# A change to a kernel

A Trainium2 kernel in raw Bass. Each change is traced through the code before it is run; then its result is given, and at the end why.

## The inputs

From the reference program:

~~~python
kernel_name = 'mk_cond_resid_d4_seqx_r2_62f061'
~~~

The reference program's inputs, by name, type and shape:

~~~text
x: float32 [2, 2048, 512]
cond_1024: float32 [2, 512]
L0_cond_Wx: float32 [512, 512]
L0_cond_Wh: float32 [512, 512]
L0_cond_b: float32 [512]
L2_cond_W_ih: float32 [512, 512]
L2_cond_W_hh: float32 [512, 512]
L2_cond_b_ih: float32 [512]
L2_cond_b_hh: float32 [512]
L3_cond_Wz: float32 [1024, 512]
L3_cond_bz: float32 [512]
L3_cond_Wr: float32 [1024, 512]
L3_cond_br: float32 [512]
L3_cond_Wh: float32 [1024, 512]
L3_cond_bh: float32 [512]
L3_cond_Wp: float32 [512, 512]
L3_cond_bp: float32 [512]
~~~

## The kernel

This version passes the check below.

~~~python
import concourse.bass as bass
from concourse import mybir
from contextlib import ExitStack
B, T, D = 2, 2048, 512
P = 128
QUAD = 32
NJ = P // QUAD
KT = D // P
STEPS = QUAD // B
ROWS = STEPS * B
CHUNKS = T // STEPS
PROP = 4
LAG = 2
GROUPS = STEPS // PROP
HALF = STEPS // 2
PARTS = 3
def cond_resid_kernel(nc, xT, condT, w_rnn_x, w_rnn_h, b_rnn, w_ih, w_hh, b_ih, b_hh,
                      w_rc_x, w_z_x, w_r_h, w_z_h, w_c_h, b_rcz, w_p, b_p, rnn_spill, gates_spill, out):
    fp32, bf16 = mybir.dt.float32, mybir.dt.bfloat16
    ALU = mybir.AluOpType
    ACT = mybir.ActivationFunctionType
    ctx = ExitStack()
    with ctx:
        def sb(name, *free, dtype=fp32):
            return ctx.enter_context(nc.sbuf_tensor(name, [P, *free], dtype))[:]
        def sem(name):
            return ctx.enter_context(nc.semaphore(name))
        rnn_x = sb("rnn_x", KT, D)
        rnn_h = sb("rnn_h", KT, NJ, P)
        rnn_h_parts = sb("rnn_h_parts", KT, NJ, PARTS, P, dtype=bf16)
        ih = sb("ih", KT, D)
        hh = sb("hh", KT, D)
        rc_x = sb("rc_x", KT, NJ, 2 * P)
        z_x = sb("z_x", KT, D)
        r_h = sb("r_h", KT, D)
        z_h = sb("z_h", KT, D)
        c_h = sb("c_h", KT, D)
        prop_w = sb("prop_w", KT, D)
        bias_ih = sb("bias_ih", KT)
        bias_hh = sb("bias_hh", KT)
        bias_rnn = sb("bias_rnn", P)
        bias_rcz = sb("bias_rcz", 3, P)
        bias_p = sb("bias_p", P)
        zeros = sb("zeros", QUAD)
        cond = sb("cond", KT, B)
        ones = sb("ones", QUAD)
        x_next = sb("x_next", KT, ROWS)
        x_mid = sb("x_mid", KT, ROWS)
        rnn_hist = sb("rnn_hist", KT, ROWS)
        rnn_rows = sb("rnn_rows", P)
        gates_rows = sb("gates_rows", 3, P)
        rnn_seeds = sb("rnn_seeds", STEPS, PARTS, P)
        gates_seeds = sb("gates_seeds", STEPS, 3, P)
        x1 = sb("x1", KT, ROWS)
        qx = sb("qx", KT, ROWS)
        qx_half = sb("qx_half", 2, ROWS)
        qx_sum = sb("qx_sum", ROWS)
        logit = sb("logit", ROWS)
        top = sb("top", STEPS)
        shifted = sb("shifted", ROWS)
        expd = sb("expd", ROWS)
        denom = sb("denom", STEPS)
        inv = sb("inv", STEPS)
        weight = sb("weight", ROWS)
        weight1 = sb("weight1", ROWS)
        x2 = sb("x2", KT, ROWS)
        mid_T = sb("mid_T", KT, ROWS)
        mid_pre = sb("mid_pre", KT, ROWS)
        mid_tanh = sb("mid_tanh", KT, ROWS)
        x3_new = sb("x3_new", KT, ROWS)
        x3 = sb("x3", KT, ROWS)
        y = sb("y", KT, ROWS)
        h_term = sb("h_term", KT, B)
        h_term_a = sb("h_term_a", KT, B)
        h_term_T = sb("h_term_T", KT, QUAD)
        l_parts = sb("l_parts", KT, PARTS, B, dtype=bf16)
        l_rest = sb("l_rest", KT, B)
        l_T = sb("l_T", PARTS * P)
        l_pre = sb("l_pre", KT, B)
        r_tanh, z_tanh = sb("r_tanh", KT, B), sb("z_tanh", KT, B)
        h_half = sb("h_half", KT, B)
        rh = sb("rh", KT, B)
        one_less_z = sb("one_less_z", KT, B)
        h_prop = sb("h_prop", KT, B)
        scan_mul = sb("scan_mul", KT, B, 2)
        scan_add = sb("scan_add", KT, B, 2)
        gru_hist = sb("gru_hist", STEPS, KT, B, 2)
        def bank(name):
            return ctx.enter_context(nc.psum_tensor(name, [P, 512], fp32))
        ps_r, ps_z, ps_c, ps_l, ps_p, ps_logit, ps_mid, ps_proj = (
            bank(n) for n in ("ps_r", "ps_z", "ps_c", "ps_l", "ps_p", "ps_logit", "ps_mid", "ps_proj"))
        r_T, z_T, c_T, p_T = (ps[:, P:2 * P].rearrange("p (k r) -> p k r", k=KT) for ps in (ps_r, ps_z, ps_c, ps_p))
        loaded_rnn, loaded_ih, loaded_gru = sem("loaded_rnn"), sem("loaded_ih"), sem("loaded_gru")
        x_next_loaded, x_mid_loaded, stored = sem("x_next_loaded"), sem("x_mid_loaded"), sem("stored")
        banks_clear, banks_open, ones_set, states_set = sem("banks_clear"), sem("banks_open"), sem("ones_set"), sem("states_set")
        h_term_product, h_term_T_done = sem("h_term_product"), sem("h_term_T_done")
        h_term_a_done, h_term_ready = sem("h_term_a_done"), sem("h_term_ready")
        l_seeded, l_product, l_T_done, l_pre_done, l_tanh_done = (
            sem(n) for n in ("l_seeded", "l_product", "l_T_done", "l_pre_done", "l_tanh_done"))
        l_high_done, l_rest_done, l_middle_done, l_ready = (sem(n) for n in ("l_high_done", "l_rest_done", "l_middle_done", "l_ready"))
        weight_parts = sem("weight_parts")
        r_seeded, r_product, r_T_done, r_tanh_done = (sem(n) for n in ("r_seeded", "r_product", "r_T_done", "r_tanh_done"))
        z_seeded, z_product, z_T_done, z_tanh_done = (sem(n) for n in ("z_seeded", "z_product", "z_T_done", "z_tanh_done"))
        c_seeded, c_product, c_T_done, c_tanh_done = (sem(n) for n in ("c_seeded", "c_product", "c_T_done", "c_tanh_done"))
        h_half_done, rh_ready, z_done, one_less_z_done, kept_done, h_ready = (
            sem(n) for n in ("h_half_done", "rh_ready", "z_done", "one_less_z_done", "kept_done", "h_ready"))
        p_seeded, p_product, p_T_done, p_ready = (sem(n) for n in ("p_seeded", "p_product", "p_T_done", "p_ready"))
        x1_done, qx_done, qx_half_done, qx_sum_done = (sem(n) for n in ("x1_done", "qx_done", "qx_half_done", "qx_sum_done"))
        logit_product, logit_done, top_done, shifted_done = (sem(n) for n in ("logit_product", "logit_done", "top_done", "shifted_done"))
        expd_done, denom_done, inv_done, weight_done = (sem(n) for n in ("expd_done", "denom_done", "inv_done", "weight_done"))
        weight1_done, x2_done, mid_product, mid_T_done = (sem(n) for n in ("weight1_done", "x2_done", "mid_product", "mid_T_done"))
        mid_pre_done, mid_tanh_done, x3_new_done, rc_in_product = (sem(n) for n in ("mid_pre_done", "mid_tanh_done", "x3_new_done", "rc_in_product"))
        rc_rows_done, z_in_product, z_rows_done = (sem(n) for n in ("rc_rows_done", "z_in_product", "z_rows_done"))
        rnn_in_product, rnn_rows_done = sem("rnn_in_product"), sem("rnn_rows_done")
        rnn_spilled, gates_spilled, seeds_clear = sem("rnn_spilled"), sem("gates_spilled"), sem("seeds_clear")
        rnn_fetched = [sem("rnn_fetched_0"), sem("rnn_fetched_1")]
        gates_fetched = [sem("gates_fetched_0"), sem("gates_fetched_1")]
        y_ready, x3_ready = sem("y_ready"), sem("x3_ready")
        def after(engine, semaphore, count):
            if not isinstance(count, int) or count > 0:
                engine.wait_ge(semaphore, count)
        def parts(i):
            if not isinstance(i, int):
                return True, True, True, True
            return i < CHUNKS, 1 <= i <= CHUNKS, LAG <= i, i + 2 < CHUNKS
        def next_rnn(i):
            return not isinstance(i, int) or i + 1 < CHUNKS
        def next_gru(i):
            return not isinstance(i, int) or LAG <= i + 1 < CHUNKS + LAG
        def last_step(i, u):
            return isinstance(i, int) and i == CHUNKS + LAG - 1 and u == STEPS - 1
        def all_iterations(engine, iteration):
            for i in range(LAG + 1):
                iteration(i)
            with engine.Fori(LAG + 1, CHUNKS - 2) as i:
                iteration(i)
            for i in range(CHUNKS - 2, CHUNKS + LAG):
                iteration(i)
        block = ctx.enter_context(nc.Block())
        @block.sync
        def _(sp):
            sp.dma_start(x_next[:, :, :], xT[0, :, :, :]).then_inc(x_next_loaded, 16)
            for tile, dram in ((rnn_x, w_rnn_x), (bias_rnn, b_rnn), (cond, condT), (rnn_h.rearrange("p k j n -> p k (j n)"), w_rnn_h)):
                sp.dma_start(tile, dram).then_inc(loaded_rnn, 16)
            sp.dma_start(x_mid[:, :, :], xT[0, :, :, :]).then_inc(x_mid_loaded, 16)
            for tile, dram in ((hh, w_hh), (bias_ih, b_ih), (bias_hh, b_hh), (ih, w_ih)):
                sp.dma_start(tile, dram).then_inc(loaded_ih, 16)
            def spill_rnn(chunk):
                sp.wait_ge(rnn_rows_done, chunk + 1)
                for half in range(2):
                    after(sp, rnn_fetched[half], 16 * B * chunk)
                sp.dma_start(rnn_spill, rnn_rows[:, :]).then_inc(rnn_spilled, 16)
            def fetch_rnn(chunk, half):
                steps = slice(HALF * half, HALF * (half + 1))
                sp.wait_ge(rnn_spilled, 16 * (chunk + 1))
                after(sp, l_seeded, STEPS * chunk - STEPS + HALF * (half + 1))
                for b in range(B):
                    sp.dma_start(rnn_seeds[b:P:QUAD, steps, 0, :], rnn_spill.rearrange("(j t b) n -> j t b n", j=NJ, b=B)[:, steps, b, :])\
                      .then_inc(rnn_fetched[half], 16)
            def fetch_gates(chunk, half):
                steps = slice(HALF * half, HALF * (half + 1))
                sp.wait_ge(gates_spilled, 16 * (chunk + 1))
                for seeded in (r_seeded, z_seeded, c_seeded):
                    after(sp, seeded, STEPS * chunk - STEPS + HALF * (half + 1))
                for b in range(B):
                    sp.dma_start(gates_seeds[b:P:QUAD, steps, :, :],
                                 gates_spill.rearrange("(j t b) g n -> j t b g n", j=NJ, b=B)[:, steps, b, :, :])\
                      .then_inc(gates_fetched[half], 16)
            sp.wait_ge(rnn_in_product, 1)
            sp.dma_start(x_next[:, :, :], xT[1, :, :, :]).then_inc(x_next_loaded, 16)
            sp.wait_ge(seeds_clear, 3)
            spill_rnn(0)
            fetch_rnn(0, 0)
            fetch_rnn(0, 1)
            for tile, dram in ((rc_x, w_rc_x), (z_x, w_z_x), (bias_rcz, b_rcz), (bias_p, b_p), (r_h, w_r_h), (z_h, w_z_h),
                               (c_h, w_c_h), (prop_w, w_p)):
                sp.dma_start(tile, dram).then_inc(loaded_gru, 16)
            def iteration(i):
                rnn, mid, gru, proj = parts(i)
                if proj:
                    sp.wait_ge(rnn_in_product, i + 2)
                    sp.dma_start(x_next[:, :, :], xT[i + 2, :, :, :]).then_inc(x_next_loaded, 16)
                if mid and (not isinstance(i, int) or i < CHUNKS):
                    sp.wait_ge(x1_done, i)
                    sp.dma_start(x_mid[:, :, :], xT[i, :, :, :]).then_inc(x_mid_loaded, 16)
                if next_rnn(i):
                    spill_rnn(i + 1)
                    fetch_rnn(i + 1, 0)
                if mid:
                    sp.wait_ge(rc_rows_done, i)
                    sp.wait_ge(z_rows_done, i)
                    for half in range(2):
                        after(sp, gates_fetched[half], 16 * B * (i - 1))
                    sp.dma_start(gates_spill, gates_rows[:, :, :]).then_inc(gates_spilled, 16)
                    fetch_gates(i - 1, 0)
                    fetch_gates(i - 1, 1)
                if next_rnn(i):
                    fetch_rnn(i + 1, 1)
                if gru:
                    sp.wait_ge(y_ready, i - LAG + 1)
                    sp.dma_start(out[i - LAG, :, :, :], y[:, :, :]).then_inc(stored, 16)
            all_iterations(sp, iteration)
            sp.wait_ge(stored, 16 * CHUNKS)
        @block.gpsimd
        def _(pool):
            tt = nc.gpsimd.tensor_tensor
            nc.gpsimd.memset(ones[:, :], 1.0).then_inc(ones_set, 1)
            nc.gpsimd.memset(rnn_seeds[:, :, :, :], 0.0).then_inc(seeds_clear, 1)
            nc.gpsimd.memset(gates_seeds[:, :, :, :], 0.0).then_inc(seeds_clear, 1)
            nc.gpsimd.memset(zeros[:, :], 0.0).then_inc(seeds_clear, 1)
            pool.wait_ge(loaded_rnn, 16 * 4)
            pool.wait_ge(loaded_ih, 16 * 4)
            pool.wait_ge(h_term_T_done, 1)
            tt(h_term_a[:, :, :], h_term_T[:, :, 0:B], bias_hh[:, :].unsqueeze(2).to_broadcast([P, KT, B]), ALU.add).then_inc(h_term_a_done, 1)
            pool.wait_ge(h_term_a_done, 1)
            tt(h_term[:, :, :], h_term_a[:, :, :], bias_ih[:, :].unsqueeze(2).to_broadcast([P, KT, B]), ALU.add).then_inc(h_term_ready, 1)
            pool.wait_ge(h_term_ready, 1)
            def by_time(tile):
                return tile.rearrange("p k (t b) -> p k t b", b=B)
            def iteration(i):
                rnn, mid, gru, proj = parts(i)
                if mid:
                    pool.wait_ge(l_tanh_done, STEPS * i)
                    pool.wait_ge(x_mid_loaded, 16 * i)
                    tt(x1[:, :, :], x_mid[:, :, :], rnn_hist[:, :, :], ALU.add).then_inc(x1_done, 1)
                    pool.wait_ge(x1_done, i)
                    for k in range(KT):
                        last = tt(qx[:, k, :].rearrange("p (t b) -> p t b", b=B), x1[:, k, :].rearrange("p (t b) -> p t b", b=B),
                                  cond[:, k, :].unsqueeze(1).to_broadcast([P, STEPS, B]), ALU.mult)
                    last.then_inc(qx_done, 1)
                    pool.wait_ge(qx_done, i)
                    tt(qx_half[:, :, :], qx[:, 0:2, :], qx[:, 2:4, :], ALU.add).then_inc(qx_half_done, 1)
                    pool.wait_ge(qx_half_done, i)
                    tt(qx_sum[:, :], qx_half[:, 0, :], qx_half[:, 1, :], ALU.add).then_inc(qx_sum_done, 1)
                    pool.wait_ge(top_done, i)
                    pair = logit[:, :].rearrange("p (t b) -> p t b", b=B)
                    tt(shifted[:, :].rearrange("p (t b) -> p t b", b=B), pair, top[:, :].unsqueeze(2).to_broadcast([P, STEPS, B]),
                       ALU.subtract).then_inc(shifted_done, 1)
                    pool.wait_ge(expd_done, i)
                    epair = expd[:, :].rearrange("p (t b) -> p t b", b=B)
                    tt(denom[:, :], epair[:, :, 0], epair[:, :, 1], ALU.add).then_inc(denom_done, 1)
                    pool.wait_ge(inv_done, i)
                    tt(weight[:, :].rearrange("p (t b) -> p t b", b=B), epair, inv[:, :].unsqueeze(2).to_broadcast([P, STEPS, B]),
                       ALU.mult).then_inc(weight_done, 1)
                    pool.wait_ge(weight_done, i)
                    tt(weight1[:, :], weight[:, :], ones[:, :], ALU.add).then_inc(weight1_done, 1)
                    pool.wait_ge(weight1_done, i)
                    tt(x2[:, :, :], x1[:, :, :], weight1[:, :].unsqueeze(1).to_broadcast([P, KT, ROWS]), ALU.mult).then_inc(x2_done, 1)
                    pool.wait_ge(mid_T_done, i)
                    for k in range(KT):
                        last = tt(mid_pre[:, k, :].rearrange("p (t b) -> p t b", b=B), mid_T[:, k, :].rearrange("p (t b) -> p t b", b=B),
                                  h_term[:, k, :].unsqueeze(1).to_broadcast([P, STEPS, B]), ALU.add)
                    last.then_inc(mid_pre_done, 1)
                    pool.wait_ge(mid_tanh_done, i)
                    tt(x3_new[:, :, :], x2[:, :, :], mid_tanh[:, :, :], ALU.add).then_inc(x3_new_done, 1)
                if gru:
                    pool.wait_ge(h_ready, STEPS * (i - LAG + 1))
                    after(pool, stored, 16 * (i - LAG))
                    for k in range(KT):
                        last = tt(y[:, k, :].rearrange("p (t b) -> p t b", b=B), x3[:, k, :].rearrange("p (t b) -> p t b", b=B),
                                  gru_hist[:, :, k, :, 1], ALU.add)
                    last.then_inc(y_ready, 1)
                    pool.wait_ge(y_ready, i - LAG + 1)
                if mid:
                    tt(x3[:, :, :], x2[:, :, :], mid_tanh[:, :, :], ALU.add).then_inc(x3_ready, 1)
                    pool.wait_ge(x3_ready, i)
            all_iterations(pool, iteration)
        @block.tensor
        def _(pe):
            def product(psum, rows, stationary, weights, width=P, tiles=range(KT)):
                for k in tiles:
                    for j in range(NJ):
                        last = nc.tensor.matmul(psum[QUAD * j:QUAD * j + rows, 0:width], stationary(k), weights(k, j),
                                                start=(k == 0), stop=(k == KT - 1))
                return last
            def seeded_product(psum, stationary, w):
                for k in range(KT):
                    for j in range(NJ):
                        last = nc.tensor.matmul(psum[QUAD * j:QUAD * j + B, 0:P], stationary(k), w[:, k, P * j:P * (j + 1)],
                                                start=False, stop=(k == KT - 1), skip_group_check=True)
                return last
            def rnn_product():
                for k in range(KT):
                    for j in range(NJ):
                        last = nc.tensor.matmul(ps_l[QUAD * j:QUAD * j + PARTS * B, 0:PARTS * P],
                                                l_parts[:, k, :, :].rearrange("p q b -> p (q b)"),
                                                rnn_h_parts[:, k, j, :, :].rearrange("p q n -> p (q n)"),
                                                start=False, stop=(k == KT - 1), skip_group_check=True)
                return last
            def open_bank(psum, width=P):
                for j in range(NJ):
                    last = nc.tensor.matmul(psum[QUAD * j:QUAD * (j + 1), 0:width], zeros[:, :], rnn_x[:, 0, 0:width], start=True, stop=True)
                return last
            def columns(w):
                return lambda k, j: w[:, k, P * j:P * (j + 1)]
            def project_rnn_input(chunk, tiles=range(KT)):
                if tiles[0] == 0:
                    pe.wait_ge(x_next_loaded, 16 * (chunk + 1))
                    after(pe, rnn_rows_done, chunk)
                last = product(ps_proj, ROWS, lambda k: x_next[:, k, :], columns(rnn_x), tiles=tiles)
                if tiles[-1] == KT - 1:
                    last.then_inc(rnn_in_product, 1)
            pe.wait_ge(banks_clear, 1)
            pe.wait_ge(loaded_rnn, 16 * 4)
            project_rnn_input(0)
            pe.wait_ge(seeds_clear, 3)
            open_bank(ps_l, PARTS * P).then_inc(banks_open, 1)
            for psum in (ps_p, ps_r, ps_z, ps_c):
                open_bank(psum).then_inc(banks_open, 1)
            project_rnn_input(1)
            pe.wait_ge(loaded_ih, 16 * 4)
            product(ps_mid, B, lambda k: cond[:, k, :], columns(hh)).then_inc(h_term_product, 1)
            pe.wait_ge(states_set, 2)
            pe.wait_ge(weight_parts, 2 * PARTS - 1)
            pe.wait_ge(ones_set, 1)
            MID = {3: (0, 1, 2), 4: (3,)}
            RC_IN = {7: (0, 1), 11: (2, 3)}
            Z_IN = {8: (0,), 9: (1,), 10: (2,), 12: (3,)}
            RNN_IN = {13: (0,), 14: (1,), 15: (2, 3)}
            def iteration(i):
                rnn, mid, gru, proj = parts(i)
                if isinstance(i, int) and i == 1:
                    pe.wait_ge(loaded_gru, 16 * 8)
                for u in range(STEPS):
                    t_rnn = STEPS * i + u
                    t_gru = STEPS * (i - LAG) + u
                    props = GROUPS * (i - LAG) + u // PROP
                    if gru:
                        if u % PROP == 0:
                            pe.wait_ge(p_ready, props)
                            state = lambda k: h_prop[:, k, :]
                        else:
                            pe.wait_ge(h_ready, t_gru)
                            state = lambda k: gru_hist[:, u - 1, k, :, 1]
                        pe.wait_ge(r_seeded, t_gru + 1)
                        seeded_product(ps_r, state, r_h).then_inc(r_product, 1)
                        pe.wait_ge(z_seeded, t_gru + 1)
                        seeded_product(ps_z, state, z_h).then_inc(z_product, 1)
                        pe.wait_ge(c_seeded, t_gru + 1)
                        pe.wait_ge(rh_ready, t_gru + 1)
                        seeded_product(ps_c, lambda k: rh[:, k, :], c_h).then_inc(c_product, 1)
                    if rnn:
                        after(pe, l_ready, t_rnn)
                        pe.wait_ge(l_seeded, t_rnn + 1)
                        rnn_product().then_inc(l_product, 1)
                    if mid and u == 1:
                        pe.wait_ge(qx_sum_done, i)
                        for j in range(NJ):
                            last = nc.tensor.matmul(ps_logit[QUAD * j:QUAD * (j + 1), 0:ROWS], ones[:, :], qx_sum[:, :], start=True, stop=True)
                        last.then_inc(logit_product, 1)
                    if u % PROP == PROP - 1:
                        if gru and not last_step(i, u):
                            pe.wait_ge(h_ready, t_gru + 1)
                            pe.wait_ge(p_seeded, props + 1)
                            seeded_product(ps_p, lambda k: gru_hist[:, u, k, :, 1], prop_w).then_inc(p_product, 1)
                    if mid and u in MID:
                        if 0 in MID[u]:
                            pe.wait_ge(x2_done, i)
                        last = product(ps_mid, ROWS, lambda k: x2[:, k, :], columns(ih), tiles=MID[u])
                        if KT - 1 in MID[u]:
                            last.then_inc(mid_product, 1)
                    if mid and u in RC_IN:
                        if 0 in RC_IN[u]:
                            pe.wait_ge(x3_new_done, i)
                        last = product(ps_mid, ROWS, lambda k: x3_new[:, k, :], lambda k, j: rc_x[:, k, j, :], 2 * P, RC_IN[u])
                        if KT - 1 in RC_IN[u]:
                            last.then_inc(rc_in_product, 1)
                    if mid and u in Z_IN:
                        if 0 in Z_IN[u]:
                            pe.wait_ge(rnn_rows_done, i + 2 if not isinstance(i, int) else min(i + 2, CHUNKS))
                        last = product(ps_proj, ROWS, lambda k: x3_new[:, k, :], columns(z_x), tiles=Z_IN[u])
                        if KT - 1 in Z_IN[u]:
                            last.then_inc(z_in_product, 1)
                    if proj and u in RNN_IN:
                        if 0 in RNN_IN[u] and mid:
                            pe.wait_ge(z_rows_done, i)
                        project_rnn_input(i + 2, RNN_IN[u])
            all_iterations(pe, iteration)
        @block.vector
        def _(dve):
            tt = nc.vector.tensor_tensor
            for psum in (ps_r, ps_z, ps_c, ps_l, ps_p, ps_logit, ps_mid, ps_proj):
                last = nc.vector.memset(psum[:, :], 0.0)
            last.then_inc(banks_clear, 1)
            nc.vector.memset(scan_mul[:, :, :, :], 0.0).then_inc(banks_clear, 1)
            dve.wait_ge(banks_clear, 2)
            def transposed(tile, psum):
                return nc.vector.transpose(tile, psum[:, 0:P])
            def flat(tile):
                return tile.rearrange("p k r -> p (k r)")
            def rnn_input_rows(chunk):
                dve.wait_ge(rnn_in_product, chunk + 1)
                after(dve, rnn_spilled, 16 * chunk)
                tt(rnn_rows[:, :], ps_proj[:, 0:P], bias_rnn[:, :], ALU.add).then_inc(rnn_rows_done, 1)
            dve.wait_ge(loaded_rnn, 16 * 4)
            rnn_input_rows(0)
            nc.vector.tensor_copy(h_prop[:, :, :], cond[:, :, :]).then_inc(states_set, 1)
            nc.vector.tensor_copy(l_parts[:, :, 0, :], cond[:, :, :]).then_inc(l_high_done, 1)
            dve.wait_ge(l_high_done, 1)
            tt(l_rest[:, :, :], cond[:, :, :], l_parts[:, :, 0, :], ALU.subtract).then_inc(l_rest_done, 1)
            dve.wait_ge(l_rest_done, 1)
            nc.vector.tensor_copy(l_parts[:, :, 1, :], l_rest[:, :, :]).then_inc(l_middle_done, 1)
            dve.wait_ge(l_middle_done, 1)
            tt(l_parts[:, :, 2, :], l_rest[:, :, :], l_parts[:, :, 1, :], ALU.subtract).then_inc(states_set, 1)
            for part in range(PARTS):
                nc.vector.tensor_copy(rnn_h_parts[:, :, :, part, :], rnn_h[:, :, :, :]).then_inc(weight_parts, 1)
                if part < PARTS - 1:
                    dve.wait_ge(weight_parts, 2 * part + 1)
                    tt(rnn_h[:, :, :, :], rnn_h[:, :, :, :], rnn_h_parts[:, :, :, part, :], ALU.subtract).then_inc(weight_parts, 1)
                    dve.wait_ge(weight_parts, 2 * part + 2)
            dve.wait_ge(h_term_product, 1)
            transposed(flat(h_term_T[:, :, :]), ps_mid).then_inc(h_term_T_done, 1)
            rnn_input_rows(1)
            dve.wait_ge(states_set, 2)
            def rnn_T(i, u):
                dve.wait_ge(l_product, STEPS * i + u + 1)
                nc.vector.transpose(l_T[:, :], ps_l[:, 0:PARTS * P]).then_inc(l_T_done, 1)
                dve.wait_ge(l_T_done, STEPS * i + u + 1)
                nc.vector.tensor_reduce(l_pre[:, :, :], l_T.rearrange("p (w k r) -> p k r w", w=PARTS, k=KT)[:, :, 0:PARTS * B, :]
                                        .rearrange("p k (q b) w -> p k b w q", b=B), mybir.AxisListType.XY, ALU.add).then_inc(l_pre_done, 1)
            def rnn_rest(i, u):
                t = STEPS * i + u + 2
                dve.wait_ge(l_tanh_done, t - 1)
                dve.wait_ge(l_high_done, t)
                tt(l_rest[:, :, :], rnn_hist[:, :, B * u:B * (u + 1)], l_parts[:, :, 0, :], ALU.subtract).then_inc(l_rest_done, 1)
            def rnn_middle(i, u):
                dve.wait_ge(l_rest_done, STEPS * i + u + 2)
                nc.vector.tensor_copy(l_parts[:, :, 1, :], l_rest[:, :, :]).then_inc(l_middle_done, 1)
            def rnn_low(i, u):
                dve.wait_ge(l_middle_done, STEPS * i + u + 2)
                tt(l_parts[:, :, 2, :], l_rest[:, :, :], l_parts[:, :, 1, :], ALU.subtract).then_inc(l_ready, 1)
            def iteration(i):
                rnn, mid, gru, proj = parts(i)
                for u in range(STEPS):
                    t = STEPS * (i - LAG) + u
                    props = GROUPS * (i - LAG) + u // PROP
                    if gru:
                        if u % PROP == 0:
                            after(dve, p_ready, props)
                            state = h_prop[:, :, :]
                        else:
                            dve.wait_ge(h_ready, t)
                            state = gru_hist[:, u - 1, :, :, 1]
                        nc.vector.tensor_scalar(h_half[:, :, :], state, 0.5, None, ALU.mult).then_inc(h_half_done, 1)
                    if rnn and u % PROP:
                        rnn_T(i, u - 1)
                        if not gru:
                            rnn_rest(i, u - 1)
                            rnn_middle(i, u - 1)
                            rnn_low(i, u - 1)
                    if mid and u == 5:
                        dve.wait_ge(mid_product, i)
                        transposed(flat(mid_T[:, :, :]), ps_mid).then_inc(mid_T_done, 1)
                    if mid and u == 12:
                        dve.wait_ge(rc_in_product, i)
                        if isinstance(i, int) and i == 1:
                            dve.wait_ge(loaded_gru, 16 * 8)
                        after(dve, gates_spilled, 16 * (i - 1))
                        tt(gates_rows[:, 0:2, :].rearrange("p g n -> p (g n)"), ps_mid[:, 0:2 * P],
                           bias_rcz[:, 0:2, :].rearrange("p g n -> p (g n)"), ALU.add).then_inc(rc_rows_done, 1)
                    if mid and u == 13:
                        dve.wait_ge(z_in_product, i)
                        tt(gates_rows[:, 2, :], ps_proj[:, 0:P], bias_rcz[:, 2, :], ALU.add).then_inc(z_rows_done, 1)
                    if mid and u == 2:
                        dve.wait_ge(logit_product, i)
                        nc.vector.tensor_scalar(logit[:, :], ps_logit[:, 0:ROWS], float(D) ** -0.5, None, ALU.mult).then_inc(logit_done, 1)
                        dve.wait_ge(logit_done, i)
                        pair = logit[:, :].rearrange("p (t b) -> p t b", b=B)
                        tt(top[:, :], pair[:, :, 0], pair[:, :, 1], ALU.max).then_inc(top_done, 1)
                    if mid and u == 3:
                        dve.wait_ge(denom_done, i)
                        nc.vector.reciprocal(inv[:, :], denom[:, :]).then_inc(inv_done, 1)
                    if gru:
                        if rnn and u % PROP:
                            rnn_rest(i, u - 1)
                        dve.wait_ge(r_product, t + 1)
                        transposed(ps_r[:, P:2 * P], ps_r).then_inc(r_T_done, 1)
                        if rnn and u % PROP:
                            rnn_middle(i, u - 1)
                        dve.wait_ge(h_half_done, t + 1)
                        dve.wait_ge(r_tanh_done, t + 1)
                        nc.vector.scalar_tensor_tensor(rh[:, :, :], r_tanh[:, :, :], 1.0, h_half[:, :, :], ALU.add, ALU.mult).then_inc(rh_ready, 1)
                        if rnn and u % PROP:
                            rnn_low(i, u - 1)
                        dve.wait_ge(z_product, t + 1)
                        transposed(ps_z[:, P:2 * P], ps_z).then_inc(z_T_done, 1)
                        dve.wait_ge(z_tanh_done, t + 1)
                        nc.vector.tensor_scalar(one_less_z[:, :, :], z_tanh[:, :, :], -0.5, 0.5, ALU.mult, ALU.add).then_inc(one_less_z_done, 1)
                        nc.vector.tensor_scalar(scan_mul[:, :, :, 1], z_tanh[:, :, :], 0.5, 0.5, ALU.mult, ALU.add).then_inc(z_done, 1)
                        dve.wait_ge(one_less_z_done, t + 1)
                        tt(scan_add[:, :, :, 1], one_less_z[:, :, :], state, ALU.mult).then_inc(kept_done, 1)
                        dve.wait_ge(c_product, t + 1)
                        transposed(ps_c[:, P:2 * P], ps_c).then_inc(c_T_done, 1)
                        dve.wait_ge(z_done, t + 1)
                        dve.wait_ge(kept_done, t + 1)
                        if u == 0:
                            after(dve, y_ready, i - LAG)
                        dve.wait_ge(c_tanh_done, t + 1)
                        nc.vector.tensor_tensor_scan(gru_hist[:, u, :, :, :].rearrange("p k b s -> p (k b s)"),
                                                     scan_mul[:, :, :, :].rearrange("p k b s -> p (k b s)"),
                                                     scan_add[:, :, :, :].rearrange("p k b s -> p (k b s)"),
                                                     0.0, ALU.mult, ALU.add).then_inc(h_ready, 1)
                    if u % PROP == PROP - 1:
                        if rnn:
                            rnn_T(i, u)
                        if gru and not last_step(i, u):
                            dve.wait_ge(p_product, props + 1)
                            transposed(ps_p[:, P:2 * P], ps_p).then_inc(p_T_done, 1)
                        if rnn:
                            rnn_rest(i, u)
                            rnn_middle(i, u)
                            rnn_low(i, u)
                        if proj and u == STEPS - 1:
                            rnn_input_rows(i + 2)
            all_iterations(dve, iteration)
        @block.scalar
        def _(act):
            def seed(psum, rows, width=P):
                return nc.scalar.activation(psum[:, 0:width], rows, ACT.Copy)
            def seed_rnn(i, u):
                if u % HALF == 0:
                    act.wait_ge(rnn_fetched[u // HALF], 16 * B * (i + 1))
                after(act, l_T_done, STEPS * i + u)
                seed(ps_l, rnn_seeds[:, u, :, :].rearrange("p q n -> p (q n)"), PARTS * P).then_inc(l_seeded, 1)
            def seed_gate(i, u, gate, psum, T_done, seeded):
                if u % HALF == 0:
                    act.wait_ge(gates_fetched[u // HALF], 16 * B * (i - LAG + 1))
                after(act, T_done, STEPS * (i - LAG) + u)
                seed(psum, gates_seeds[:, u, gate, :]).then_inc(seeded, 1)
            def seed_next_gate(i, u, gate, psum, T_done, seeded):
                if u < STEPS - 1:
                    seed_gate(i, u + 1, gate, psum, T_done, seeded)
                elif next_gru(i):
                    seed_gate(i + 1, 0, gate, psum, T_done, seeded)
            def rnn_tanh(i, u):
                act.wait_ge(l_pre_done, STEPS * i + u + 1)
                if u == 0 and not (isinstance(i, int) and i == 0):
                    act.wait_ge(x1_done, i)
                nc.scalar.activation(rnn_hist[:, :, B * u:B * (u + 1)], l_pre[:, :, :], ACT.Tanh).then_inc(l_tanh_done, 1)
                nc.scalar.activation(l_parts[:, :, 0, :], l_pre[:, :, :], ACT.Tanh).then_inc(l_high_done, 1)
                if u < STEPS - 1:
                    seed_rnn(i, u + 1)
                elif next_rnn(i):
                    seed_rnn(i + 1, 0)
            act.wait_ge(banks_open, 5)
            act.wait_ge(states_set, 2)
            seed_rnn(0, 0)
            def iteration(i):
                rnn, mid, gru, proj = parts(i)
                for u in range(STEPS):
                    t = STEPS * (i - LAG) + u
                    props = GROUPS * (i - LAG) + u // PROP
                    if rnn and u % PROP:
                        rnn_tanh(i, u - 1)
                    if mid and u == 6:
                        act.wait_ge(mid_pre_done, i)
                        nc.scalar.activation(mid_tanh[:, :, :], mid_pre[:, :, :], ACT.Tanh).then_inc(mid_tanh_done, 1)
                    if gru:
                        act.wait_ge(r_T_done, t + 1)
                        nc.scalar.activation(r_tanh[:, :, :], r_T[:, :, 0:B], ACT.Tanh, scale=0.5).then_inc(r_tanh_done, 1)
                        seed_next_gate(i, u, 0, ps_r, r_T_done, r_seeded)
                        act.wait_ge(z_T_done, t + 1)
                        nc.scalar.activation(z_tanh[:, :, :], z_T[:, :, 0:B], ACT.Tanh, scale=0.5).then_inc(z_tanh_done, 1)
                        seed_next_gate(i, u, 2, ps_z, z_T_done, z_seeded)
                        act.wait_ge(c_T_done, t + 1)
                        nc.scalar.activation(scan_add[:, :, :, 0], c_T[:, :, 0:B], ACT.Tanh).then_inc(c_tanh_done, 1)
                        seed_next_gate(i, u, 1, ps_c, c_T_done, c_seeded)
                    if mid and u == 2:
                        act.wait_ge(shifted_done, i)
                        nc.scalar.activation(expd[:, :], shifted[:, :], ACT.Exp).then_inc(expd_done, 1)
                    if u % PROP == PROP - 1:
                        if rnn:
                            rnn_tanh(i, u)
                        if gru and not last_step(i, u):
                            act.wait_ge(p_T_done, props + 1)
                            nc.scalar.activation(h_prop[:, :, :], p_T[:, :, 0:B], ACT.Tanh).then_inc(p_ready, 1)
                            seed(ps_p, bias_p[:, :]).then_inc(p_seeded, 1)
                if isinstance(i, int) and i == LAG - 1:
                    act.wait_ge(loaded_gru, 16 * 8)
                    seed(ps_p, bias_p[:, :]).then_inc(p_seeded, 1)
                    for gate, psum, T_done, seeded in ((0, ps_r, r_T_done, r_seeded), (2, ps_z, z_T_done, z_seeded),
                                                       (1, ps_c, c_T_done, c_seeded)):
                        seed_gate(i + 1, 0, gate, psum, T_done, seeded)
            all_iterations(act, iteration)
def kernel(**inputs):
    import numpy as np
    import concourse.bacc as bacc
    from concourse.bass_utils import run_bass_kernel_spmd
    a = {k: np.asarray(v) for k, v in inputs.items()}
    def by_feature(w):
        rest = w.shape[1:]
        w = w.reshape(NJ, KT, QUAD, *rest)
        return np.ascontiguousarray(np.swapaxes(w, 1, 2).reshape(P, KT, *rest))
    def by_row(b):
        return np.ascontiguousarray(np.repeat(b.reshape(NJ, P), QUAD, axis=0))
    Wr, Wz, Wh = a["L3_cond_Wr"], a["L3_cond_Wz"], a["L3_cond_Wh"]
    rc = np.stack([Wr[:D].reshape(D, NJ, P), Wh[:D].reshape(D, NJ, P)], axis=2).reshape(D, NJ, 2 * P)
    x = a["x"].reshape(B, CHUNKS, STEPS, NJ, KT, QUAD).transpose(1, 3, 5, 4, 2, 0)
    x = np.ascontiguousarray(x.reshape(CHUNKS, P, KT, ROWS))
    arrays = {
        "xT": x, "condT": by_feature(a["cond_1024"].T),
        "w_rnn_x": by_feature(a["L0_cond_Wx"]), "w_rnn_h": by_feature(a["L0_cond_Wh"]), "b_rnn": by_row(a["L0_cond_b"]),
        "w_ih": by_feature(a["L2_cond_W_ih"].T), "w_hh": by_feature(a["L2_cond_W_hh"].T),
        "b_ih": by_feature(a["L2_cond_b_ih"]), "b_hh": by_feature(a["L2_cond_b_hh"]),
        "w_rc_x": by_feature(rc), "w_z_x": by_feature(Wz[:D]),
        "w_r_h": by_feature(Wr[D:]), "w_z_h": by_feature(Wz[D:]), "w_c_h": by_feature(Wh[D:]),
        "b_rcz": np.stack([by_row(a["L3_cond_" + n]) for n in ("br", "bh", "bz")], axis=1),
        "w_p": by_feature(a["L3_cond_Wp"]), "b_p": by_row(a["L3_cond_bp"]),
    }
    nc = bacc.Bacc("TRN2", target_bir_lowering=False, num_devices=1)
    args = [nc.dram_tensor(name, v.shape, mybir.dt.from_np(v.dtype), kind="ExternalInput").ap() for name, v in arrays.items()]
    args.append(nc.dram_tensor("rnn_spill", (P, P), mybir.dt.float32, kind="Internal").ap())
    args.append(nc.dram_tensor("gates_spill", (P, 3, P), mybir.dt.float32, kind="Internal").ap())
    args.append(nc.dram_tensor("y_out", (CHUNKS, P, KT, ROWS), mybir.dt.float32, kind="ExternalOutput").ap())
    cond_resid_kernel(nc, *args)
    got = run_bass_kernel_spmd(nc, [arrays], core_ids=[0]).results[0]["y_out"]
    got = got.reshape(CHUNKS, NJ, QUAD, KT, STEPS, B).transpose(5, 0, 4, 1, 3, 2)
    return np.ascontiguousarray(got.reshape(B, T, D))
~~~

## The check

Each version is built for the chip and then run in the instruction-level simulator with its race detector on. The run must end, and the outputs must be finite and agree with the reference within bounds. A version can fail by a data race, a semaphore race, a deadlock, NaN or inf, wrong values, a read of memory that it has not written, or a refusal by the build. The simulator fills memory that was never written with NaN and refuses most reads of bytes that still belong to an earlier tile.

## Change 1, to the kernel above

~~~diff
--- before.py
+++ after.py
@@ -13,6 +13,7 @@
 LAG = 2
 GROUPS = STEPS // PROP
 HALF = STEPS // 2
+FRONT = 2
 PARTS = 3
 def cond_resid_kernel(nc, xT, condT, w_rnn_x, w_rnn_h, b_rnn, w_ih, w_hh, b_ih, b_hh,
                       w_rc_x, w_z_x, w_r_h, w_z_h, w_c_h, b_rcz, w_p, b_p, rnn_spill, gates_spill, out):
@@ -89,7 +90,10 @@
             return ctx.enter_context(nc.psum_tensor(name, [P, 512], fp32))
         ps_r, ps_z, ps_c, ps_l, ps_p, ps_logit, ps_mid, ps_proj = (
             bank(n) for n in ("ps_r", "ps_z", "ps_c", "ps_l", "ps_p", "ps_logit", "ps_mid", "ps_proj"))
-        r_T, z_T, c_T, p_T = (ps[:, P:2 * P].rearrange("p (k r) -> p k r", k=KT) for ps in (ps_r, ps_z, ps_c, ps_p))
+        z_T = ps_z[:, P:2 * P].rearrange("p (k r) -> p k r", k=KT)
+        r_T, c_T, p_T = ([bank[:, P:2 * P].rearrange("p (k r) -> p k r", k=KT)[:, k, :] for bank, k in
+                          ((front, slice(0, FRONT)), (others, slice(FRONT, KT)))]
+                         for front, others in ((ps_p, ps_r), (ps_p, ps_c), (ps_r, ps_p)))
         loaded_rnn, loaded_ih, loaded_gru = sem("loaded_rnn"), sem("loaded_ih"), sem("loaded_gru")
         x_next_loaded, x_mid_loaded, stored = sem("x_next_loaded"), sem("x_mid_loaded"), sem("stored")
         banks_clear, banks_open, ones_set, states_set = sem("banks_clear"), sem("banks_open"), sem("ones_set"), sem("states_set")
@@ -129,6 +133,8 @@
             return not isinstance(i, int) or LAG <= i + 1 < CHUNKS + LAG
         def last_step(i, u):
             return isinstance(i, int) and i == CHUNKS + LAG - 1 and u == STEPS - 1
+        def first_step(i, u):
+            return isinstance(i, int) and i == LAG and u == 0
         def all_iterations(engine, iteration):
             for i in range(LAG + 1):
                 iteration(i)
@@ -136,6 +142,7 @@
                 iteration(i)
             for i in range(CHUNKS - 2, CHUNKS + LAG):
                 iteration(i)
+        PIECES = [(slice(0, FRONT), slice(0, QUAD * FRONT)), (slice(FRONT, KT), slice(QUAD * FRONT, P))]
         block = ctx.enter_context(nc.Block())
         @block.sync
         def _(sp):
@@ -254,7 +261,7 @@
                     pool.wait_ge(mid_tanh_done, i)
                     tt(x3_new[:, :, :], x2[:, :, :], mid_tanh[:, :, :], ALU.add).then_inc(x3_new_done, 1)
                 if gru:
-                    pool.wait_ge(h_ready, STEPS * (i - LAG + 1))
+                    pool.wait_ge(h_ready, 2 * STEPS * (i - LAG + 1))
                     after(pool, stored, 16 * (i - LAG))
                     for k in range(KT):
                         last = tt(y[:, k, :].rearrange("p (t b) -> p t b", b=B), x3[:, k, :].rearrange("p (t b) -> p t b", b=B),
@@ -273,8 +280,10 @@
                         last = nc.tensor.matmul(psum[QUAD * j:QUAD * j + rows, 0:width], stationary(k), weights(k, j),
                                                 start=(k == 0), stop=(k == KT - 1))
                 return last
-            def seeded_product(psum, stationary, w):
+            def seeded_product(psum, stationary, w, ready=None, count=None):
                 for k in range(KT):
+                    if ready is not None and k in (0, FRONT):
+                        pe.wait_ge(ready, count if k == 0 else count + 1)
                     for j in range(NJ):
                         last = nc.tensor.matmul(psum[QUAD * j:QUAD * j + B, 0:P], stationary(k), w[:, k, P * j:P * (j + 1)],
                                                 start=False, stop=(k == KT - 1), skip_group_check=True)
@@ -327,18 +336,17 @@
                     props = GROUPS * (i - LAG) + u // PROP
                     if gru:
                         if u % PROP == 0:
-                            pe.wait_ge(p_ready, props)
+                            ready, count = (p_ready, 2 * props - 1) if not first_step(i, u) else (None, None)
                             state = lambda k: h_prop[:, k, :]
                         else:
-                            pe.wait_ge(h_ready, t_gru)
+                            ready, count = h_ready, 2 * t_gru - 1
                             state = lambda k: gru_hist[:, u - 1, k, :, 1]
                         pe.wait_ge(r_seeded, t_gru + 1)
-                        seeded_product(ps_r, state, r_h).then_inc(r_product, 1)
+                        seeded_product(ps_r, state, r_h, ready, count).then_inc(r_product, 1)
                         pe.wait_ge(z_seeded, t_gru + 1)
                         seeded_product(ps_z, state, z_h).then_inc(z_product, 1)
                         pe.wait_ge(c_seeded, t_gru + 1)
-                        pe.wait_ge(rh_ready, t_gru + 1)
-                        seeded_product(ps_c, lambda k: rh[:, k, :], c_h).then_inc(c_product, 1)
+                        seeded_product(ps_c, lambda k: rh[:, k, :], c_h, rh_ready, 2 * t_gru + 1).then_inc(c_product, 1)
                     if rnn:
                         after(pe, l_ready, t_rnn)
                         pe.wait_ge(l_seeded, t_rnn + 1)
@@ -350,9 +358,8 @@
                         last.then_inc(logit_product, 1)
                     if u % PROP == PROP - 1:
                         if gru and not last_step(i, u):
-                            pe.wait_ge(h_ready, t_gru + 1)
                             pe.wait_ge(p_seeded, props + 1)
-                            seeded_product(ps_p, lambda k: gru_hist[:, u, k, :, 1], prop_w).then_inc(p_product, 1)
+                            seeded_product(ps_p, lambda k: gru_hist[:, u, k, :, 1], prop_w, h_ready, 2 * t_gru + 1).then_inc(p_product, 1)
                     if mid and u in MID:
                         if 0 in MID[u]:
                             pe.wait_ge(x2_done, i)
@@ -386,6 +393,9 @@
             dve.wait_ge(banks_clear, 2)
             def transposed(tile, psum):
                 return nc.vector.transpose(tile, psum[:, 0:P])
+            def pieces_transposed(pieces, psum, T_done):
+                for (_, columns), piece in zip(PIECES, pieces):
+                    nc.vector.transpose(piece.rearrange("p k r -> p (k r)"), psum[:, columns]).then_inc(T_done, 1)
             def flat(tile):
                 return tile.rearrange("p k r -> p (k r)")
             def rnn_input_rows(chunk):
@@ -436,10 +446,10 @@
                     props = GROUPS * (i - LAG) + u // PROP
                     if gru:
                         if u % PROP == 0:
-                            after(dve, p_ready, props)
+                            after(dve, p_ready, 2 * props)
                             state = h_prop[:, :, :]
                         else:
-                            dve.wait_ge(h_ready, t)
+                            dve.wait_ge(h_ready, 2 * t)
                             state = gru_hist[:, u - 1, :, :, 1]
                         nc.vector.tensor_scalar(h_half[:, :, :], state, 0.5, None, ALU.mult).then_inc(h_half_done, 1)
                     if rnn and u % PROP:
@@ -471,15 +481,17 @@
                         dve.wait_ge(denom_done, i)
                         nc.vector.reciprocal(inv[:, :], denom[:, :]).then_inc(inv_done, 1)
                     if gru:
+                        if u % PROP == 0:
+                            dve.wait_ge(p_seeded, props + 1)
+                        dve.wait_ge(r_product, t + 1)
+                        pieces_transposed(r_T, ps_r, r_T_done)
                         if rnn and u % PROP:
                             rnn_rest(i, u - 1)
-                        dve.wait_ge(r_product, t + 1)
-                        transposed(ps_r[:, P:2 * P], ps_r).then_inc(r_T_done, 1)
-                        if rnn and u % PROP:
                             rnn_middle(i, u - 1)
                         dve.wait_ge(h_half_done, t + 1)
-                        dve.wait_ge(r_tanh_done, t + 1)
-                        nc.vector.scalar_tensor_tensor(rh[:, :, :], r_tanh[:, :, :], 1.0, h_half[:, :, :], ALU.add, ALU.mult).then_inc(rh_ready, 1)
+                        for n, (k, _) in enumerate(PIECES):
+                            dve.wait_ge(r_tanh_done, 2 * t + n + 1)
+                            nc.vector.scalar_tensor_tensor(rh[:, k, :], r_tanh[:, k, :], 1.0, h_half[:, k, :], ALU.add, ALU.mult).then_inc(rh_ready, 1)
                         if rnn and u % PROP:
                             rnn_low(i, u - 1)
                         dve.wait_ge(z_product, t + 1)
@@ -490,22 +502,23 @@
                         dve.wait_ge(one_less_z_done, t + 1)
                         tt(scan_add[:, :, :, 1], one_less_z[:, :, :], state, ALU.mult).then_inc(kept_done, 1)
                         dve.wait_ge(c_product, t + 1)
-                        transposed(ps_c[:, P:2 * P], ps_c).then_inc(c_T_done, 1)
+                        pieces_transposed(c_T, ps_c, c_T_done)
                         dve.wait_ge(z_done, t + 1)
                         dve.wait_ge(kept_done, t + 1)
                         if u == 0:
                             after(dve, y_ready, i - LAG)
-                        dve.wait_ge(c_tanh_done, t + 1)
-                        nc.vector.tensor_tensor_scan(gru_hist[:, u, :, :, :].rearrange("p k b s -> p (k b s)"),
-                                                     scan_mul[:, :, :, :].rearrange("p k b s -> p (k b s)"),
-                                                     scan_add[:, :, :, :].rearrange("p k b s -> p (k b s)"),
-                                                     0.0, ALU.mult, ALU.add).then_inc(h_ready, 1)
+                        for n, (k, _) in enumerate(PIECES):
+                            dve.wait_ge(c_tanh_done, 2 * t + n + 1)
+                            nc.vector.tensor_tensor_scan(gru_hist[:, u, k, :, :].rearrange("p k b s -> p (k b s)"),
+                                                         scan_mul[:, k, :, :].rearrange("p k b s -> p (k b s)"),
+                                                         scan_add[:, k, :, :].rearrange("p k b s -> p (k b s)"),
+                                                         0.0, ALU.mult, ALU.add).then_inc(h_ready, 1)
                     if u % PROP == PROP - 1:
                         if rnn:
                             rnn_T(i, u)
                         if gru and not last_step(i, u):
                             dve.wait_ge(p_product, props + 1)
-                            transposed(ps_p[:, P:2 * P], ps_p).then_inc(p_T_done, 1)
+                            pieces_transposed(p_T, ps_p, p_T_done)
                         if rnn:
                             rnn_rest(i, u)
                             rnn_middle(i, u)
@@ -525,7 +538,7 @@
             def seed_gate(i, u, gate, psum, T_done, seeded):
                 if u % HALF == 0:
                     act.wait_ge(gates_fetched[u // HALF], 16 * B * (i - LAG + 1))
-                after(act, T_done, STEPS * (i - LAG) + u)
+                after(act, T_done, (1 if gate == 2 else 2) * (STEPS * (i - LAG) + u))
                 seed(psum, gates_seeds[:, u, gate, :]).then_inc(seeded, 1)
             def seed_next_gate(i, u, gate, psum, T_done, seeded):
                 if u < STEPS - 1:
@@ -556,14 +569,16 @@
                         act.wait_ge(mid_pre_done, i)
                         nc.scalar.activation(mid_tanh[:, :, :], mid_pre[:, :, :], ACT.Tanh).then_inc(mid_tanh_done, 1)
                     if gru:
-                        act.wait_ge(r_T_done, t + 1)
-                        nc.scalar.activation(r_tanh[:, :, :], r_T[:, :, 0:B], ACT.Tanh, scale=0.5).then_inc(r_tanh_done, 1)
+                        for n, (k, _) in enumerate(PIECES):
+                            act.wait_ge(r_T_done, 2 * t + n + 1)
+                            nc.scalar.activation(r_tanh[:, k, :], r_T[n][:, :, 0:B], ACT.Tanh, scale=0.5).then_inc(r_tanh_done, 1)
                         seed_next_gate(i, u, 0, ps_r, r_T_done, r_seeded)
                         act.wait_ge(z_T_done, t + 1)
                         nc.scalar.activation(z_tanh[:, :, :], z_T[:, :, 0:B], ACT.Tanh, scale=0.5).then_inc(z_tanh_done, 1)
                         seed_next_gate(i, u, 2, ps_z, z_T_done, z_seeded)
-                        act.wait_ge(c_T_done, t + 1)
-                        nc.scalar.activation(scan_add[:, :, :, 0], c_T[:, :, 0:B], ACT.Tanh).then_inc(c_tanh_done, 1)
+                        for n, (k, _) in enumerate(PIECES):
+                            act.wait_ge(c_T_done, 2 * t + n + 1)
+                            nc.scalar.activation(scan_add[:, k, :, 0], c_T[n][:, :, 0:B], ACT.Tanh).then_inc(c_tanh_done, 1)
                         seed_next_gate(i, u, 1, ps_c, c_T_done, c_seeded)
                     if mid and u == 2:
                         act.wait_ge(shifted_done, i)
@@ -572,8 +587,9 @@
                         if rnn:
                             rnn_tanh(i, u)
                         if gru and not last_step(i, u):
-                            act.wait_ge(p_T_done, props + 1)
-                            nc.scalar.activation(h_prop[:, :, :], p_T[:, :, 0:B], ACT.Tanh).then_inc(p_ready, 1)
+                            for n, (k, _) in enumerate(PIECES):
+                                act.wait_ge(p_T_done, 2 * props + n + 1)
+                                nc.scalar.activation(h_prop[:, k, :], p_T[n][:, :, 0:B], ACT.Tanh).then_inc(p_ready, 1)
                             seed(ps_p, bias_p[:, :]).then_inc(p_seeded, 1)
                 if isinstance(i, int) and i == LAG - 1:
                     act.wait_ge(loaded_gru, 16 * 8)
~~~

### Trace

1. The diff, hunk by hunk.
- `FRONT = 2`.
- `r_T`, `c_T`, `p_T` become two pieces each. Piece 0 (k 0:2, columns 128:192) of r and of c lies in `ps_p`, and of p in `ps_r`. Piece 1 (k 2:4, columns 192:256) stays in its own bank. `z_T` is unchanged.
- `first_step` and `PIECES` (source columns 0:64 and 64:128) are new.
- Pool: the `h_ready` count doubles.
- PE: `seeded_product` waits `count` at k=0 and `count + 1` at k=2; four outer waits move inside it.
- DVE: `pieces_transposed`; doubled `p_ready` and `h_ready` waits; a new `p_seeded` wait; the r transposes move ahead of `rnn_rest`; `rh` and the scan run in two pieces.
- ACT: `seed_gate` doubles the r and c counts; the r, c and p tanh run in two pieces.

2. Shapes and operands. `bank[:, P:2*P]` viewed as [p,4,32] and sliced to k 0:2 is 64 contiguous columns, so `"p k r -> p (k r)"` groups. The source `psum[:, 0:64]` is [128,64], fp32 into PSUM on DVE. The DVE transpose works in 32×32 blocks, so each half holds whole blocks and k stays aligned. The comprehension's `bank` is local to the comprehension. `gru_hist[:, u, k, :, :]` with k of width 2 is 8 contiguous elements. `scan_mul[..., 0]` stays 0 from the memset, so every pair restarts the scan and a split at k=2 leaves the values unchanged. The SBUF inputs all start at partition 0.

3. Counts. `r_T_done`, `c_T_done`, `r_tanh_done`, `c_tanh_done`, `rh_ready` and `h_ready` rise by 2 per step; `p_T_done` and `p_ready` by 2 per group.
- t=0 (i=2, u=0): PE has no `p_ready` wait; `h_prop` comes from `states_set` 2, awaited in the prologue. The c product waits `rh_ready` 1, then 2.
- t=1: PE waits `h_ready` 1 then 2, both posted by step 0's scans.
- t=3: the p product waits `h_ready` 7, 8. At t=4, props=1, PE waits `p_ready` 1, 2 and DVE waits 2.
- i=3, u=0: props=4, waits 7 and 8, after 4 groups.
- Last trip, i=129: the pool waits `h_ready` 2·16·128=4096, the full total. `last_step` drops only the final p group, which nothing awaits.
- The z product has no state wait of its own, but PE already passed both waits inside the r product.
- `seed_gate`: gate 2 is z with factor 1; r and c wait 2(t+1), meaning both pieces have been read.

4. Can one count be met by the wrong increment? Each doubled semaphore has one incrementing engine. The Trainium skill, page "PSUM — Partial Sum Buffer", states that the ScalarE and VectorE queues are strict FIFO and that a semaphore update attached to an engine instruction fires on its completion. Each odd count is the first piece's increment, and every wait names an exact piece. No semaphore race shows.

5. The same page states that two engines on one bank × quadrant collide even at disjoint columns, reads included. Step order on DVE: r0 (reads `ps_r`, writes `ps_p`), r1 (reads and writes `ps_r`). ACT's tanh r0 reads `ps_p` after `r_T_done` 2t+1 while r1 works in `ps_r`: different banks. Tanh r1 and the seed of `ps_r` follow `r_T_done` 2t+2. The c pieces behave alike with `ps_c`. For p: p0 reads `ps_p` and writes `ps_r`; tanh p0 reads `ps_r` while p1 works in `ps_p`. The seed of `ps_p` stands behind ACT's wait for `p_T_done` 2·props+2.

6. Does r0's write to `ps_p[:, 128:192]` meet ACT's earlier use of that bank?
- u%4≠0: the last ACT access is tanh c0 of step t−1. DVE waited `c_tanh_done` 2(t−1)+1 before that step's scan. Closed.
- u%4=0: tanh p1 and `seed(ps_p, bias_p)`. `after(dve, p_ready, 2 * props)` covers the tanh; `dve.wait_ge(p_seeded, props + 1)` covers the seed. At t=0 the count is 1, from the seed at i=1; at t=4 it is 2. ACT posts it without needing anything of step t, so no cycle forms.
- PE's p product of the last group was awaited by DVE through `p_product`.

7. c0 overwrites `ps_p[:, 128:192]`, which tanh r0 read. DVE waited `r_tanh_done` 2t+1 before `rh`. That orders the overwrite.

8. Does PE's p product at u=3 write `ps_p` while ACT reads c0 there? The k=0 matmuls wait `h_ready` 2t+1, posted by scan 0, which waited `c_tanh_done` 2t+1. So tanh c0 and the c0 write are complete. DVE's next `ps_p` access follows `p_product`. Tanh c1 touches only `ps_c`. The seed in columns 0:128 is untouched by transposes into 128:192, and DVE writes leave the written-bits alone, so accumulation onto the seed holds.

9. p0 writes `ps_r[:, 128:192]` at u=3. ACT's seed of `ps_r` for step t+1 increments `r_seeded`, which DVE never waits on. Is it ordered? ACT issues that seed before the z tanh and both c tanh of step t, and DVE waits `z_tanh_done` and `c_tanh_done` before p0. With the FIFO queue, three later ACT instructions have completed by then. No cross-engine wait names the seed itself, so this rests on in-order completion. At u=7 the seed may stall on `gates_fetched`, which holds the z tanh behind it as well. At u=15 the same holds.

10. PE's r product of step t+1 writes `ps_r` while ACT may read p0 there? It waits `p_ready` 2·props−1, the increment of tanh p0 itself, at k=0. DVE's p0 write precedes that tanh. The k=2 matmuls wait for `h_prop[:, 2:4]`. PE in `ps_r` alongside tanh p1 in `ps_p` is no conflict. Tanh p0 against the earlier seed is the same engine on other columns.

11. SBUF overwrites. `rh` of step t+1 follows DVE's `c_product` wait of step t. `h_prop` piece 0 is rewritten after `p_T_done`, behind all readers of the group's first step. `scan_add[..., 0]` at t+1 follows `c_T_done`, which lies behind the `h_ready` 2t wait, or behind `p_product` and `h_ready` when u%4=0. `r_tanh` at t+1 follows `r_product`, after `c_product`, after `rh_ready`. `gru_hist` keeps its `y_ready` wait.

12. The moved transposes. DVE now waits `r_product` before `rnn_rest`. PE's r product needs `h_ready` of t−1 and `r_seeded`, posted in ACT's step t−1. `rnn_rest` needs `rnn_tanh(i, u-1)`, which ACT issues before tanh r and which needs only `rnn_T`, issued earlier. `rnn_middle` keeps its `l_rest_done` wait. No cycle. Every piece is written before ACT reads it, and all banks were cleared at the start.

13. Weighing. Counts agree on first, middle and last trips, and values are the same sums. The riskiest new access is p0's write into `ps_r` after ACT's seed of that bank; it is closed by `dve.wait_ge(z_tanh_done, t + 1)` and the `c_tanh_done` waits on later ACT instructions. A data race there is the residual risk. The version should pass.

Verdict before the run: it passes the check (chance of passing: 77 in 100).

### Result

The version passed the check.

## Why change 1 passed

A near version failed with a data race:

~~~text
PsumBankConflict: PSUM bank conflict (core 0): DVE WRITE(ps_p) and the earlier Activation WRITE(ps_p) both use PSUM bank 4, partitions 0-31, and nothing orders them: the earlier instruction is Activation instruction #151 and engine DVE is only synchronized with Activation instructions through #150.
Prior Instruction I-12959 : ACT Activation out=[dt.float32@ps_p_set:[[512, 128], [1, 128]]] in=[dt.float32@bias_p_set:[[128, 128], [1, 128]], 0, 1, 0] func=ActivationFunctionType.Copy  update:S[p_seeded]++1
Current Instruction I-9297 : DVE StreamTranspose wait:S[r_product]>=5 out=[dt.float32@ps_p_set+128:[[512, 128], [1, 64]]] in=[dt.float32@ps_r_set:[[512, 128], [1, 64]]]  update:S[r_T_done]++1
~~~

From that version to this one:

~~~diff
--- before.py
+++ after.py
@@ -482,4 +482,6 @@
                         nc.vector.reciprocal(inv[:, :], denom[:, :]).then_inc(inv_done, 1)
                     if gru:
+                        if u % PROP == 0:
+                            dve.wait_ge(p_seeded, props + 1)
                         dve.wait_ge(r_product, t + 1)
                         pieces_transposed(r_T, ps_r, r_T_done)
~~~

The easiest place to break was the first piece of the r transpose at the start of a group. It writes `ps_p` columns 128:192, a bank that ScalarE has just seeded with `seed(ps_p, bias_p[:, :])` in columns 0:128. The Trainium skill, page "PSUM — Partial Sum Buffer", states that two engines on one bank × quadrant collide even at disjoint columns; the message applies the same rule.

`dve.wait_ge(p_seeded, props + 1)` under `u % PROP == 0` orders the pair. The near version lacks it. Its message names I-9297, the transpose waiting `r_product>=5` (t=4, props=1), against I-12959, the seed that posts `p_seeded`. VectorE was synchronized only through Activation #150, likely the second p tanh, awaited by `after(dve, p_ready, 2 * props)`. The seed is #151, issued after that tanh, so `p_ready` 2 does not cover it; `p_seeded` 2 does.

The same seed stands in the kernel before the change. There VectorE touched `ps_p` inside the loop only after `p_product`, which TensorE posts after `pe.wait_ge(p_seeded, props + 1)`.

The mirror case, the first p piece written into `ps_r` after its seed, is covered by the waits on `z_tanh_done` and `c_tanh_done`, posted by later ScalarE instructions. A run on the chip: not run.

The trace in hindsight. The forecast was right. Step 6 decided it: it paired the first r piece with the seed of `ps_p` and closed it with the `p_seeded` wait, count 2 at t=4, the pair in the near version's message. Step 11 has one wrong count: for step t+1 it cites "the `h_ready` 2t wait"; that wait is 2(t+1), which is what covers both scans of step t, so the conclusion stands. Step 12 says that `rnn_tanh(i, u-1)` needs only `rnn_T`; at u=1 it also waits `x1_done`, which the pool posts after waits on the previous chunk's tanh, so there is still no cycle. Step 13 ranked the write into `ps_r` as riskiest; the run shows a fault only for the `ps_p` write. The doubt of step 9 is settled for the simulator: the message counts synchronization "through" an instruction number, so a wait on a later ScalarE instruction covers the earlier seed.

To carry over. When a change moves an engine's PSUM write into another bank, list every other engine's last access to that bank, at any columns, and check that a wait covers it. A wait on one ScalarE instruction does not cover the seed issued right after it.
